# A change to a kernel

A Trainium2 kernel in raw Bass. Each change is traced through the code before it is run; then its result is given, and at the end why.

## The inputs

From the reference program:

~~~python
kernel_name = 'mk_adaln_ffn_d1_seqx_r2_1dd338'
~~~

The reference program's inputs, by name, type and shape:

~~~text
x: float32 [4, 1024, 512]
cond_512: float32 [4, 256]
L0_cond_W: float32 [1536, 512]
L0_cond_b: float32 [512]
L0_ffn_w1: float32 [2048, 512]
L0_ffn_b1: float32 [2048]
L0_ffn_w2: float32 [512, 2048]
L0_ffn_b2: float32 [512]
~~~

## The kernel

This version passes the check below. Parts that the changes do not touch are left out, as marked.

~~~python
from contextlib import ExitStack
import concourse.bass as bass
from concourse import mybir
ALU = mybir.AluOpType
ACT = mybir.ActivationFunctionType
AX = mybir.AxisListType
F32 = mybir.dt.float32
F32R = mybir.dt.float32r
BF16 = mybir.dt.bfloat16
I32 = mybir.dt.int32
I16 = mybir.dt.int16
I8 = mybir.dt.int8
U8 = mybir.dt.uint8
P = 128
TB = 512
EPS = 1e-8
LOWEST = -3.0e38
INT_EDGE = 2.0 ** 31
BANKS = 8
CONDB_AT, B1_AT = 64, 128
def adaln_quantized_ffn(nc, x, cond, cond_w, cond_b, w1, b1, w2, b2, out):
    B, S, D = x.shape
    C = cond.shape[1]
    F = w1.shape[0]
    T = B * S
    NB = T // TB
    KD = D // P
    FT = F // P
    TJ = TB // P
    KC = 2 * KD
    CK = C // P
    Q = P // 4
    SLOTS = NB // 2
    FQ = FT // 4
    WC = 4 * D
# ... lines 36 to 43 stand in the diff
    spill = nc.dram_tensor("hidden_spill", [SLOTS, P, HB], F32, kind="Internal").ap()
    with ExitStack() as ctx:
        def sb(name, shape, dt=F32, stack=ctx):
            return stack.enter_context(nc.sbuf_tensor(name, shape, dt))
        def sem(name):
            return ctx.enter_context(nc.semaphore(name))
        ident = sb("ident", [P, P])
        ident_bf = sb("ident_bf", [P, P], BF16)
        ones_col = sb("ones_col", [P, 1])
        fold = sb("fold", [P, B])
        condb_col = sb("condb_col", [P, KD])
        b1_col = sb("b1_col", [P, FT])
        xsum = sb("xsum", [P, NB * KD])
        raw_max = sb("raw_max", [P, NB * KD])
        bias1 = sb("bias1", [P, KD, B])
        bias1_inv = sb("bias1_inv", [P, KD, B])
        top1 = sb("top1", [P, B, KD])
        col = sb("col", [P, 1])
        s_in = sb("s_in", [P, 1])
        s_in_inv = sb("s_in_inv", [P, 1])
        wmax = sb("wmax", [P, 2, 4])
        winv = sb("winv", [P, 2, 4])
        sw1 = sb("sw1", [P, FT])
        sw2 = sb("sw2", [P, KD])
        s1 = sb("s1", [P, FT])
        s1_inv = sb("s1_inv", [P, FT])
        qb1 = sb("qb1", [P, FT])
        qb1_t = sb("qb1_t", [P, FT])
        qb1_i = sb("qb1_i", [P, FT], I32)
        hmax = sb("hmax", [P, FT])
        htop = sb("htop", [P, FT])
        s_h = sb("s_h", [P, 1])
        s_h_inv = sb("s_h_inv", [P, 1])
        s_quant = sb("s_quant", [P, FT])
        s2_b = sb("s2_b", [P, D])
        b2_b = sb("b2_b", [P, D])
        steps = sb("steps", [P, 2, 4, TB], I16)
        w1_t = sb("w1_t", [P, FT, KD, P], BF16)
        w2_t = sb("w2_t", [P, FT, D], BF16)
# ... lines 83 to 99 stand in the diff
        b1_rows = rows[0:FT, C + P:C + 2 * P]
        bias_in = rows[:, 0:(KD + CK) * Q].rearrange("p (k q) -> p k q", q=Q)
        act_q = pool_r[:, :].bitcast(BF16)
        x_res = pool_r
        w_in = pool_q[:, :].rearrange("p (b c) -> p b c", b=2)
        hid_q = [w1_t[:, :, :, :].rearrange("p f k q -> p f (k q)"),
                 pool_q[:, :].bitcast(BF16).rearrange("p (f t) -> p f t", t=TB)]
        bias_parts = steps[:, 0, 0:2, :].bitcast(F32).rearrange("p a b -> p (a b)")
        diag = steps[:, 1, 3, :].bitcast(F32)[:, 0:P]
        b2_tmp = steps[:, 1, 0:2, :].bitcast(F32).rearrange("p a b -> p (a b)")
# ... lines 110 to 117 stand in the diff
        rows_landed = sem("rows_landed")
        b2_landed = sem("b2_landed")
        w_landed = [sem("w_landed0"), sem("w_landed1")]
        zeroed = sem("zeroed")
        ident_ready = sem("ident_ready")
        dve_step = sem("dve_step")
        cols_turned = sem("cols_turned")
        cw_hi_ready = sem("cw_hi_ready")
        cw_lo_ready = sem("cw_lo_ready")
        x_turned = sem("x_turned")
        hi_ready = sem("hi_ready")
        lo_ready = sem("lo_ready")
        rel_done = sem("rel_done")
        rel_taken = sem("rel_taken")
        winv_ready = sem("winv_ready")
        sw_ready = sem("sw_ready")
        w_steps_ready = sem("w_steps_ready")
        w_bf_ready = sem("w_bf_ready")
        w_turned = sem("w_turned")
        cols_taken = sem("cols_taken")
        mean_ready = sem("mean_ready")
        bias_done = sem("bias_done")
        parts_ready = sem("parts_ready")
        top_ready = sem("top_ready")
        top_spread = sem("top_spread")
        last_peaked = sem("last_peaked")
        last_taken = sem("last_taken")
        s_in_ready = sem("s_in_ready")
        act_steps_ready = sem("act_steps_ready")
# ... lines 147 to 150 left out
        sw2_copied = sem("sw2_copied")
# ... lines 152 to 155 left out
        xres_landed = [sem("xres_landed0"), sem("xres_landed1")]
# ... lines 157 to 160 left out
        y_done = sem("y_done")
        y_taken = sem("y_taken")
        sums_ready = sem("sums_ready")
        stored = [sem("stored0"), sem("stored1")]
        last_pieces = [(j, bank[TJ + j], slice(0, D)) for j in range(TJ - 1)]
        last_pieces += [(TJ - 1, bank[BANKS - 1], slice(0, D // 2)), (TJ - 1, bank[0], slice(D // 2, D))]
        block = ctx.enter_context(nc.Block())
# ... lines 168 to 176 stand in the diff
                if chunks is w1_chunks:
                    dst = dst.rearrange("p (j d) -> p j d", j=4)
                    src = src.rearrange("a p j d -> (a p) j d")
# ... lines 180 to 228 stand in the diff
                    sp.wait_ge(spilled[par], 16 + 16 * FQ * it)
                    for q in range(FQ):
                        sp.wait_ge(h_taken, BANKS + FT * n + 4 * (q + 1))
                        sp.dma_start(
                            spill[bass.ds(n, 1), :, q * 4 * TB:(q + 1) * 4 * TB].rearrange("a p c -> (a p) c"),
                            hidden[:, bass.ds(n * HB + q * 4 * TB, 4 * TB)]).then_inc(spilled[par], 16)
# ... lines 235 to 241 stand in the diff
                sp.wait_ge(reloaded[par], 16 + 16 * FQ * it)
                for q in range(FQ):
                    sp.wait_ge(hid_ready, 2 + FQ * n + q + 1)
                    sp.dma_start(
                        hidden[:, bass.ds(n * HB + q * 4 * TB, 4 * TB)],
                        spill[bass.ds(n, 1), :, q * 4 * TB:(q + 1) * 4 * TB].rearrange("a p c -> (a p) c")
# ... lines 248 to 255 stand in the diff
                for par in range(2):
                    n = 2 * it + par
# ... lines 258 to 272 stand in the diff
            sp.wait_ge(stored[1], 16 * (SLOTS - 1 + len(last_pieces)))
        @block.gpsimd
        def _(pool):
            pool.memset(ident[:, :], 0.0).then_inc(zeroed, 1)
            pool.memset(ident_bf[:, :], 0.0).then_inc(zeroed, 1)
            pool.wait_ge(zeroed, 2)
# ... lines 279 to 338 stand in the diff
                               start=(k < 4), stop=(k >= KC - 4))
# ... lines 340 to 346 stand in the diff
                mm = pe.matmul(XT[3][:, k * B:(k + 1) * B], bias_parts[:, k * P:(k + 1) * P], fold[:, :],
# ... lines 348 to 366 stand in the diff
            def product1(n, ft):
                pe.wait_ge(h_taken, FT * n + ft + 1)
                for k in range(KD):
                    mm = pe.matmul(bank[ft % BANKS][:, :], w1_t[:, ft, k, :],
                                   act_q[:, bass.ds(n * (KD * TB) + k * TB, TB)],
                                   start=(k == 0), stop=(k == KD - 1))
                mm.then_inc(h_done, 1)
            pe.wait_ge(h_taken, BANKS)
# ... lines 375 to 381 stand in the diff
            for k in range(1, KD):
                pe.wait_ge(first_act_ready, k + 2)
                for ft in range(BANKS):
                    mm = pe.matmul(bank[ft][:, :], w1_t[:, ft, k, :], act_q[:, k * TB:(k + 1) * TB],
                                   start=False, stop=(k == KD - 1))
                    if k == KD - 1:
                        mm.then_inc(h_done, 1)
            for ft in range(BANKS, FT):
                product1(0, ft)
            for blocks in ((1, SLOTS), (SLOTS, NB)):
                with pe.Fori(*blocks) as n:
                    pe.wait_ge(act_q_ready, 1 + n + 1)
                    for ft in range(FT):
                        product1(n, ft)
            pe.wait_ge(h_taken, FT * (NB - 1) + BANKS + 11)
            pe.wait_ge(w_turned, 16 * NB)
            keep_warm(6, w2_t[:, 0, :], bank[2])
            spread_top(2)
            keep_warm(5, w2_t[:, 0, :], bank[2])
            pe.sem_inc(y_done, 1)
            def product2(n, par, tiles, first=False):
                for ft in range(FT):
                    if first and 0 < ft < 4:
                        pe.wait_ge(first_hid_ready, ft + 2)
                    elif not (first and ft == 0) and ft % 4 == 0:
                        pe.wait_ge(hid_ready, 2 + FQ * n + ft // 4 + 1)
                    for j in tiles:
                        if first and ft == 0 and j % 2 == 0:
                            pe.wait_ge(first_hid_ready, j // 2 + 1)
                        mm = pe.matmul(bank[TJ * par + j][:, :], hid_q[par][:, ft, j * P:(j + 1) * P],
                                       w2_t[:, ft, :], start=(ft == 0), stop=(ft == FT - 1))
                mm.then_inc(y_done, 1)
            for n in range(2):
                pe.wait_ge(y_taken, n + 1)
                product2(n, n, range(TJ), first=(n == 0))
            with pe.Fori(1, NB // 2 - 1) as it:
                for par in range(2):
                    pe.wait_ge(y_taken, 2 * it + par + 1)
                    product2(2 * it + par, par, range(TJ))
            pe.wait_ge(y_taken, NB - 2 + 1)
            product2(NB - 2, 0, range(TJ))
            pe.wait_ge(y_taken, NB - 1 + 1)
            for i, (j, y_bank, cols) in enumerate(last_pieces):
                if i == TJ:
                    pe.wait_ge(y_taken, NB + 1)
                for ft in range(FT):
                    if i == 0 and ft % 4 == 0:
                        pe.wait_ge(hid_ready, 2 + FQ * (NB - 1) + ft // 4 + 1)
                    mm = pe.matmul(y_bank[:, cols], hid_q[1][:, ft, j * P:(j + 1) * P], w2_t[:, ft, cols],
                                   start=(ft == 0), stop=(ft == FT - 1))
# ... lines 432 to 473 stand in the diff
            act_steps = steps_u8[:, 0:KD * TB]
            def quantize_act(n, b):
                act.wait_ge(act_q_ready, 1 + n)
                for k in range(KD):
                    ins = act.activation(act_steps[:, k * TB:(k + 1) * TB],
                                         raw[:, bass.ds((n * KD + k) * TB, TB)], ACT.Identity,
                                         scale=s_in_inv[:, 0:1], bias=bias1_inv[:, k, bass.ds(b, 1)])
                ins.then_inc(act_steps_ready, 1)
                act.wait_ge(act_steps_ready, SLOTS + 1 + n + 1)
                act.activation(act_q[:, bass.ds(n * (KD * TB), KD * TB)], act_steps, ACT.Copy
                               ).then_inc(act_q_ready, 1)
            quantize_act(1, 0)
            with act.Fori(1, B) as b:
                for par in range(2):
                    quantize_act(2 * b + par, b)
            def quantize_hidden(n, slot, q):
                act.wait_ge(hid_ready, FQ * n + q + 1)
                for f in range(4):
                    ft = 4 * q + f
                    ins = act.activation(steps[:, q % 2, f, :], hidden[:, bass.ds(slot * HB + ft * TB, TB)],
                                         ACT.Copy, scale=s_quant[:, ft:ft + 1])
                ins.then_inc(steps_ready, 1)
            act.wait_ge(s_h_ready, 1)
            act.activation(s_quant[:, :], s1[:, :], ACT.Copy, scale=s_h_inv[:, 0:1]).then_inc(s_quant_ready, 1)
            act.wait_ge(s_quant_ready, 1)
            act.sem_inc(steps_ready, 1)
# ... lines 500 to 503 left out
            with act.Fori(2, SLOTS) as slot:
                for q in range(FQ):
                    quantize_hidden(slot, slot, q)
            with act.Fori(0, SLOTS // 2) as it:
                for par in range(2):
                    slot = 2 * it + par
                    act.wait_ge(reloaded[par], 16 + 16 * FQ * (it + 1))
                    for q in range(FQ):
                        quantize_hidden(SLOTS + slot, slot, q)
        @block.vector
        def _(dve):
            done = [0]
            def step(ins):
                done[0] += 1
                ins.then_inc(dve_step, 1)
                dve.wait_ge(dve_step, done[0])
            def mark(ins):
# ... lines 521 to 610 stand in the diff
                                      ).then_inc(mean_ready, 1)
# ... lines 612 to 625 stand in the diff
                all_tops = XT[0][:, 0:P]
                step(dve.tensor_scalar(all_tops, all_tops, 1.0 / 255.0, EPS / 255.0, ALU.mult, ALU.max,
# ... lines 628 to 634 stand in the diff
            for i, (k, cols) in enumerate([(0, slice(0, HALF)), (0, slice(HALF, TB))]
                                          + [(k, slice(0, TB)) for k in range(1, KD)]):
                at = slice(k * TB + cols.start, k * TB + cols.stop)
                step(dve.tensor_scalar(steps[:, 1, k, cols], raw[:, at], bias1[:, k, 0:1],
                                       s_in_inv[:, 0:1], ALU.add, ALU.mult))
                dve.tensor_scalar(act_q[:, at], steps[:, 1, k, cols], 0.0, 255.0,
                                  ALU.max, ALU.min).then_inc(first_act_ready, 1)
                if i == 0:
                    dve.wait_ge(last_taken, 1)
                    dve.sem_inc(h_taken, BANKS)
                if i == 1:
                    dve.tensor_scalar(bias1_inv[:, :, :], bias1[:, :, :], s_in_inv[:, 0:1], None, ALU.mult
                                      ).then_inc(s_in_ready, 1)
            dve.sem_inc(act_steps_ready, 1)
            def rounded(value, as_int, kept):
                step(dve.tensor_copy(as_int, value))
                step(dve.tensor_scalar(kept, value, -INT_EDGE, INT_EDGE, ALU.max, ALU.min))
                step(dve.tensor_tensor(value, value, kept, ALU.subtract))
                step(dve.tensor_tensor(value, value, as_int, ALU.add))
            step(dve.tensor_scalar(s1[:, :], sw1[:, :], s_in[:, 0:1], None, ALU.mult))
# ... lines 655 to 657 left out
            def take_h(n, slot, spill_wait):
                if spill_wait is None:
                    dve.wait_ge(act_steps_ready, 1 + SLOTS * slot)
                else:
                    dve.wait_ge(*spill_wait)
                dve.wait_ge(h_taken, BANKS + FT * n)
                for ft in range(FT):
                    dve.wait_ge(h_done, FT * n + ft + 1)
                    dve.tensor_scalar(hidden[:, bass.ds(slot * HB + ft * TB, TB)], bank[ft % BANKS][:, :],
                                      qb1[:, ft:ft + 1], hmax[:, ft:ft + 1], ALU.add, ALU.max,
                                      accum_out=hmax[:, ft:ft + 1]).then_inc(h_taken, 1)
# ... lines 669 to 671 left out
            dve.wait_ge(sw2_copied, 1)
            step(dve.reciprocal(b2_tmp, s2_b[:, :]))
            step(dve.tensor_tensor(b2_b[:, :], b2_b[:, :], b2_tmp, ALU.mult))
            with dve.Fori(0, SLOTS // 2) as it:
                for par in range(2):
                    slot = 2 * it + par
                    take_h(SLOTS + slot, slot, (spilled[par], 16 + 16 * FQ * (it + 1)))
            dve.wait_ge(h_taken, BANKS + FT * NB)
# ... lines 680 to 682 left out
            dve.sem_inc(s_h_ready, 1)
            dve.sem_inc(hid_ready, 2)
# ... lines 685 to 691 left out
            def finish_last():
                for i, (j, y_bank, cols) in enumerate(last_pieces):
# ... lines 694 to 696 left out
                    dve.tensor_tensor(xs, xs, y, ALU.add).then_inc(y_taken, 1)
            def finish(n, par, slot, landed, casts=()):
                xs = [x_res[:, bass.ds(slot * WC + j * D, D)] for j in range(TJ)]
                ys = [bank[TJ * par + j][:, :] for j in range(TJ)]
                dve.wait_ge(xres_landed[par], landed)
                for j in range(TJ):
                    dve.tensor_tensor(xs[j], xs[j], b2_b[:, :], ALU.add).then_inc(sums_ready, 1)
                dve.wait_ge(y_done, n + 2)
                for j in range(TJ):
                    dve.tensor_tensor(ys[j], ys[j], s2_b[:, :], ALU.mult).then_inc(sums_ready, 1)
                for q in casts:
                    cast_hidden(n + 2, q, par)
                for j in range(TJ):
                    dve.wait_ge(sums_ready, 2 * TJ * n + TJ + j + 1)
                    ins = dve.tensor_tensor(xs[j], xs[j], ys[j], ALU.add)
                ins.then_inc(y_taken, 1)
            dve.sem_inc(y_taken, 1)
# ... lines 714 to 719 left out
            dve.sem_inc(hid_ready, 1)
# ... lines 721 to 725 left out
            dve.sem_inc(y_taken, 1)
# ... lines 727 to 739 left out
            dve.wait_ge(xres_landed[1], 16 * SLOTS)
# ... lines 741 to 743 left out
            dve.wait_ge(dve_step, x_summed)
# ... lines 745 to 766 left out
~~~

## The check

Each version is built for the chip and then run in the instruction-level simulator with its race detector on. The run must end, and the outputs must be finite and agree with the reference within bounds. A version can fail by a data race, a semaphore race, a deadlock, NaN or inf, wrong values, a read of memory that it has not written, or a refusal by the build. The simulator fills memory that was never written with NaN and refuses most reads of bytes that still belong to an earlier tile. The race detector takes semaphore waits and drains, with what follows from them, as order. Queue order serves between TensorE's matmuls and transposes, except in the row-tile case below; on another engine it does not order a compute instruction's write after an earlier compute instruction's read, whatever the distance. It also counts as data races, when nothing orders them, two engines on one PSUM bank and 32-partition quadrant, reads included; two matmuls from different row tiles of one tiling mode into one bank and quadrant; and two Pool instructions in which different Q7 cores both read or both write the same 16 partitions, the cores being counted from each operand's start partition. A wait on an engine's compute instruction covers its earlier compute instructions. Most reads of SBUF or PSUM bytes last written under another tensor's name are refused, padding included.

## Change 1, to the kernel above

~~~diff
--- before.py
+++ after.py
@@ -36,8 +36,14 @@
     HALF = TB // 2
     HB = FT * TB
     assert S == 2 * TB and D == TB and F == WC and NB == 2 * B == 2 * KD and NB % 4 == 0
-    x_blocks = x.rearrange("b s d -> (b s) d").rearrange("(n p j) d -> n p (j d)", p=P, j=TJ)
-    out_blocks = out.rearrange("b s d -> (b s) d").rearrange("(n p j) d -> n p (j d)", p=P, j=TJ)
+    R = 32
+    CG = P // R
+    TQ = TB // R
+    assert CG == KD
+    x_blocks = x.rearrange("b s d -> (b s) d").rearrange("(n j p) d -> n p j d", p=P, j=TJ)
+    x_squares = x.rearrange("b s d -> (b s) d").rearrange("(n q i) (c e) -> n c i q e", q=TQ, i=R, c=CG)
+    out_blocks = out.rearrange("b s d -> (b s) d").rearrange("(n j p) d -> n p j d", p=P, j=TJ)
+    cw_turned = cond_w.rearrange("(g p k) o -> g p k o", p=P, k=KD)
     cw_rows = cond_w.rearrange("(k p) o -> p k o", p=P)
     w1_chunks = w1.rearrange("(c j p) d -> c p j d", p=P, j=4)
     w2_chunks = w2.rearrange("(c p) f -> c p f", p=P)
@@ -83,17 +89,19 @@
         pool_r = sb("pool_r", [P, NB * 1024])
         pool_q = sb("pool_q", [P, 2 * WC])
         with ExitStack() as first:
-            x_in = sb("x_in", [P, 2, TJ, D], F32, first)
+            x_in = sb("x_in", [P, 2, TJ * D], F32, first)
             x_hi = sb("x_hi", [P, 2, KD, TB], F32R, first)
             x_lo = sb("x_lo", [P, 2, KD, TB], F32R, first)
             cw_hi = sb("cw_hi", [P, KD, D], F32R, first)
             cw_lo = sb("cw_lo", [P, KD, D], F32R, first)
         hidden = sb("hidden", [P, SLOTS * HB])
         raw = hidden[:, 2 * HB:4 * HB]
+        x_t = raw[:, (NB - 1) * KD * TB:NB * KD * TB].rearrange("p (k t) -> p k t", k=KD)
         cw_in = pool_r[:, 0:KD * D].rearrange("p (k o) -> p k o", k=KD)
         cw_rest = pool_r[:, KD * D:3 * KD * D].rearrange("p (k o) -> p k o", k=KC)
         w_steps = pool_r[:, 3 * KD * D:3 * KD * D + WC // 4].bitcast(I8)
-        w_bf = pool_r[:, 3 * KD * D + WC // 4:3 * KD * D + WC // 4 + WC // 2].bitcast(BF16)
+        w_bf = [pool_r[:, 3 * KD * D + WC // 4:3 * KD * D + WC // 4 + WC // 2].bitcast(BF16),
+                pool_r[:, 0:WC // 2].bitcast(BF16)]
         rows = pool_r[:, 15 * WC // 4:4 * WC]
         cond_rows = rows[0:B, 0:C].rearrange("b (k p) -> b k p", k=CK)
         condb_rows = rows[0:KD, C:C + P]
@@ -110,8 +118,8 @@
         steps_u8 = steps[:, :, :, :].bitcast(U8).rearrange("p a b t -> p (a b t)")
         bank = [ctx.enter_context(nc.psum_tensor(f"bank{i}", [P, 512], F32)) for i in range(BANKS)]
         XT = bank[0:4]
-        REL = bank[4:6]
-        x0_landed = sem("x0_landed")
+        REL = bank[4:8]
+        x0_landed = [sem(f"x0_landed{j}") for j in range(TJ)]
         x_landed = [sem("x_landed0"), sem("x_landed1")]
         cw_landed = [sem(f"cw_landed{k}") for k in range(KD)]
         rest_landed = sem("rest_landed")
@@ -168,9 +176,9 @@
         @block.sync
         def _(sp):
             def load_x(n, par):
-                sp.dma_start(x_in[:, par, :, :].rearrange("p j d -> p (j d)"),
-                             x_blocks[bass.ds(n, 1), :, :].rearrange("a p c -> (a p) c")
-                             ).then_inc(x_landed[par], 16)
+                for c in range(CG):
+                    sp.dma_start(x_in[c * R:(c + 1) * R, par, :].rearrange("i (q e) -> i q e", q=TQ),
+                                 x_squares[n, c, :, :, :]).then_inc(x_landed[par], 16)
             def load_w(chunks, n, par):
                 dst = w_in[:, par, :]
                 src = chunks[bass.ds(n, 1)]
@@ -180,49 +188,40 @@
                 else:
                     src = src.rearrange("a p f -> (a p) f")
                 sp.dma_start(dst, src).then_inc(w_landed[par], 16)
-            def load_half(h, landed):
-                half = slice(h * TJ // 2, (h + 1) * TJ // 2)
-                sp.dma_start(x_in[:, 0, half, :].rearrange("p j d -> p (j d)"),
-                             x_blocks[0, :, half.start * D:half.stop * D]).then_inc(landed, 16)
-            def load_cw(chunks):
-                for k in chunks:
-                    sp.dma_start(cw_in[:, k, :], cw_rows[:, k, :]).then_inc(cw_landed[k], 16)
-            load_half(0, x0_landed)
-            load_cw(range(KD // 2))
-            load_half(1, x_landed[0])
-            sp.dma_start(cond_rows, cond.rearrange("b (k p) -> b k p", p=P)).then_inc(rows_landed, 16)
-            sp.dma_start(condb_rows, cond_b.rearrange("(k p) -> k p", p=P)).then_inc(rows_landed, 16)
-            sp.dma_start(b1_rows, b1.rearrange("(k p) -> k p", p=P)).then_inc(rows_landed, 16)
-            load_cw(range(KD // 2, KD))
-            load_x(1, 1)
+            for j in range(TJ):
+                sp.dma_start(x_in[:, 0, j * D:(j + 1) * D], x_blocks[0, :, j, :]).then_inc(x0_landed[j], 16)
+            sp.dma_start(x_in[:, 1, :].rearrange("p (j d) -> p j d", d=D), x_blocks[1]).then_inc(x_landed[1], 16)
             load_w(w1_chunks, 0, 0)
-            load_w(w1_chunks, 1, 1)
             for par in range(2):
                 sp.sem_inc(spilled[par], 16)
                 sp.sem_inc(reloaded[par], 16)
             def turn_w(n):
-                sp.wait_ge(w_bf_ready, 1 + n + 1)
+                sp.wait_ge(w_bf_ready, n + 1)
                 if n < KD:
                     dst = w1_t[:, 4 * n:4 * n + 4, :, :].rearrange("p f k q -> p (f k) q")
                 else:
                     dst = w2_t[:, :, (n - KD) * P:(n - KD + 1) * P]
-                sp.dma_start_transpose(dst, w_bf).then_inc(w_turned, 16)
-            for n in range(2):
-                sp.wait_ge(x_turned, KD * (n + 1))
-                load_x(n + 2, n)
-                sp.wait_ge(w_steps_ready, 4 * (n + 1))
-                load_w(w1_chunks, n + 2, n)
-                if n == 1:
-                    sp.dma_start(cw_rest, cw_rows[:, KD:3 * KD, :]).then_inc(rest_landed, 16)
+                sp.dma_start_transpose(dst, w_bf[n % 2]).then_inc(w_turned, 16)
+            sp.wait_ge(x_turned, KD)
+            load_x(2, 0)
+            load_w(w1_chunks, 1, 1)
+            for n in range(NB):
+                if n + 3 < NB:
+                    sp.wait_ge(x_turned, KD * (n + 2))
+                    load_x(n + 3, (n + 1) % 2)
+                if n + 2 < NB:
+                    sp.wait_ge(w_steps_ready, 4 * (n + 1))
+                    if n + 2 < KD:
+                        load_w(w1_chunks, n + 2, n % 2)
+                    else:
+                        load_w(w2_chunks, n + 2 - KD, n % 2)
+                turn_w(n)
+                if n == 2:
+                    sp.dma_start(cw_rest[:, 0:KD, :], cw_turned[1]).then_inc(rest_landed, 16)
+                if n == 3:
+                    sp.dma_start(cw_rest[:, KD:KC, :], cw_rows[:, 2 * KD:3 * KD, :]).then_inc(rest_landed, 16)
+                if n == 5:
                     sp.dma_start(b2_b[:, :], b2.partition_broadcast(P)).then_inc(b2_landed, 16)
-                turn_w(n)
-            for n in range(2, NB):
-                if n + 2 < NB:
-                    sp.wait_ge(x_turned, KD * (n + 1))
-                    load_x(n + 2, n % 2)
-                    sp.wait_ge(w_steps_ready, 4 * (n + 1))
-                    load_w(w2_chunks, n - 2, n % 2)
-                turn_w(n)
             with sp.Fori(0, SLOTS // 2) as it:
                 for par in range(2):
                     n = 2 * it + par
@@ -235,7 +234,8 @@
             for i in range(SLOTS):
                 sp.wait_ge(h_done, FT * (2 * i + 2))
                 sp.wait_ge(xres_landed[i % 2], 16 * (i // 2))
-                sp.dma_start(x_res[:, i * WC:(i + 1) * WC], x_blocks[i + SLOTS]).then_inc(xres_landed[i % 2], 16)
+                sp.dma_start(x_res[:, i * WC:(i + 1) * WC].rearrange("p (j d) -> p j d", d=D), x_blocks[i + SLOTS]
+                             ).then_inc(xres_landed[i % 2], 16)
             for par in range(2):
                 sp.wait_ge(spilled[par], 16 + 16 * FQ * SLOTS // 2)
             def reload(n, it, par):
@@ -248,8 +248,9 @@
                     ).then_inc(reloaded[par], 16)
             def store(n, slot, blk, par):
                 sp.wait_ge(y_taken, 2 + n + 1)
-                sp.dma_start(out_blocks[bass.ds(blk, 1), :, :].rearrange("a p c -> (a p) c"),
-                             x_res[:, bass.ds(slot * WC, WC)]).then_inc(stored[par], 16)
+                sp.dma_start(out_blocks[bass.ds(blk, 1), :, :, :].rearrange("a p j d -> (a p) j d"),
+                             x_res[:, bass.ds(slot * WC, WC)].rearrange("p (j d) -> p j d", d=D)
+                             ).then_inc(stored[par], 16)
             with sp.Fori(0, SLOTS // 2) as it:
                 for par in range(2):
                     reload(2 * it + par, it, par)
@@ -258,15 +259,15 @@
                     store(n, n, n + SLOTS, par)
                     sp.wait_ge(stored[par], 16 * (it + 1))
                     sp.wait_ge(xres_landed[par], 16 * (SLOTS // 2 + it))
-                    sp.dma_start(x_res[:, bass.ds(n * WC, WC)],
-                                 x_blocks[bass.ds(n, 1), :, :].rearrange("a p c -> (a p) c")
+                    sp.dma_start(x_res[:, bass.ds(n * WC, WC)].rearrange("p (j d) -> p j d", d=D),
+                                 x_blocks[bass.ds(n, 1), :, :, :].rearrange("a p j d -> (a p) j d")
                                  ).then_inc(xres_landed[par], 16)
             for n in range(SLOTS - 1):
                 store(n + SLOTS, n, n, n % 2)
             n = SLOTS - 1
             for i, (j, _, cols) in enumerate(last_pieces):
                 sp.wait_ge(y_taken, 2 + NB - 1 + i + 1)
-                sp.dma_start(out_blocks[n, :, j * D + cols.start:j * D + cols.stop],
+                sp.dma_start(out_blocks[n, :, j, cols],
                              x_res[:, n * WC + j * D + cols.start:n * WC + j * D + cols.stop]
                              ).then_inc(stored[1], 16)
             sp.wait_ge(stored[0], 16 * SLOTS)
@@ -279,60 +280,81 @@
             for m in (ident, ident_bf):
                 pool.affine_select(out=m[:, :], in_=m[:, :], compare_op=ALU.not_equal, fill=1.0, base=0,
                                    pattern=[[-1, P]], channel_multiplier=1).then_inc(ident_ready, 1)
+            for n in range(2, NB):
+                for k in range(KD):
+                    pool.wait_ge(hi_ready, KD * n + k + 1)
+                    pool.tensor_tensor(x_lo[:, n % 2, k, :], x_t[:, k, :], x_hi[:, n % 2, k, :].bitcast(F32),
+                                       ALU.subtract).then_inc(lo_ready, 1)
         @block.tensor
         def _(pe):
             pe.wait_ge(ident_ready, 2)
             def keep_warm(products, moving, free_bank):
                 for _ in range(products):
                     pe.matmul(free_bank[:, 0:moving.shape[-1]], ident_bf[:, :], moving, start=True, stop=True)
-            def turn_x(n, it, par):
-                pe.wait_ge(x_landed[par], 16 * (it + 1))
-                for k in range(KD):
-                    pe.wait_ge(lo_ready, KD * (n - 1) + k + 1)
-                    for j in range(TJ):
-                        mm = pe.transpose(XT[k][:, j * P:(j + 1) * P], x_in[:, par, j, k * P:(k + 1) * P],
-                                          ident[:, :])
-                    mm.then_inc(x_turned, 1)
-            def relation(n, par, ot):
-                pe.wait_ge(rel_taken, KD * n + ot + 1)
+            def turned_by_pe(n, j, k):
+                return pe.transpose(XT[k][:, j * P:(j + 1) * P],
+                                    x_in[:, n, j * D:(j + 1) * D].rearrange("p (r k) -> p k r", k=KD)[:, k, :],
+                                    ident[:, :])
+            def product(n, k, ot, w, v):
+                return pe.matmul(REL[ot][:, :], w[:, k, ot * P:(ot + 1) * P], v[:, n % 2, k, :],
+                                 start=(k == 0 and w is cw_hi and v is x_hi),
+                                 stop=(k == KD - 1 and w is cw_lo))
+            def relation(n, ot):
+                pe.wait_ge(rel_taken, KD * (n - 1) + ot + 1)
                 for k in range(KD):
                     if ot == 0:
                         pe.wait_ge(lo_ready, KD * n + k + 1)
-                        pe.wait_ge(cw_lo_ready, k + 1)
-                    for m, (w, v) in enumerate(((cw_hi, x_hi), (cw_hi, x_lo), (cw_lo, x_hi))):
-                        mm = pe.matmul(REL[ot % 2][:, :], w[:, k, ot * P:(ot + 1) * P], v[:, par, k, :],
-                                       start=(k == 0 and m == 0), stop=(k == KD - 1 and m == 2))
+                    for w, v in ((cw_hi, x_hi), (cw_hi, x_lo), (cw_lo, x_hi)):
+                        mm = product(n, k, ot, w, v)
                 mm.then_inc(rel_done, 1)
-            for h, landed in enumerate((x0_landed, x_landed[0])):
-                keep_warm((20, 9)[h], ident_bf[:, :], REL[0])
-                pe.wait_ge(landed, 16)
+            keep_warm(26, ident_bf[:, :], REL[0])
+            for j in range(TJ):
+                pe.wait_ge(x0_landed[j], 16)
                 for k in range(KD):
-                    for j in range(h * TJ // 2, (h + 1) * TJ // 2):
-                        mm = pe.transpose(XT[k][:, j * P:(j + 1) * P], x_in[:, 0, j, k * P:(k + 1) * P],
-                                          ident[:, :])
-                    if h == 1:
+                    mm = turned_by_pe(0, j, k)
+                    if j == TJ - 1:
                         mm.then_inc(x_turned, 1)
+                keep_warm(3, ident_bf[:, :], REL[1])
+            for k in range(KD - 1):
+                pe.wait_ge(cw_hi_ready, k + 1)
+                pe.wait_ge(hi_ready, k + 1)
+                for ot in range(KD):
+                    product(0, k, ot, cw_hi, x_hi)
+                pe.wait_ge(cw_lo_ready, k + 1)
+                for ot in range(KD):
+                    product(0, k, ot, cw_lo, x_hi)
+                pe.wait_ge(lo_ready, k + 1)
+                for ot in range(KD):
+                    product(0, k, ot, cw_hi, x_lo)
             pe.wait_ge(rows_landed, 48)
-            turned = bank[7]
+            turned = bank[0]
             for k in range(CK):
                 pe.transpose(turned[:, k * B:(k + 1) * B], cond_rows[:, k, :], ident[0:B, 0:B])
             pe.transpose(turned[:, CONDB_AT:CONDB_AT + KD], condb_rows, ident[0:KD, 0:KD])
             pe.transpose(turned[:, B1_AT:B1_AT + FT], b1_rows, ident[0:FT, 0:FT]).then_inc(cols_turned, 1)
-            with pe.Fori(0, NB // 2 - 1) as it:
-                for par in range(2):
-                    n = 2 * it + par
-                    relation(n, par, 0)
-                    turn_x(n + 1, it + par, 1 - par)
-                    for ot in range(1, KD):
-                        relation(n, par, ot)
-            n = NB - 2
-            relation(n, 0, 0)
-            turn_x(n + 1, NB // 2 - 1, 1)
-            for ot in range(1, KD):
-                relation(n, 0, ot)
+            k = KD - 1
+            pe.wait_ge(cw_hi_ready, KD)
+            pe.wait_ge(hi_ready, KD)
+            for ot in range(KD):
+                product(0, k, ot, cw_hi, x_hi)
+            pe.wait_ge(lo_ready, KD)
+            pe.wait_ge(cw_lo_ready, KD)
+            for ot in range(KD):
+                product(0, k, ot, cw_hi, x_lo)
+                product(0, k, ot, cw_lo, x_hi).then_inc(rel_done, 1)
+                if ot == 0:
+                    pe.wait_ge(x_landed[1], 16)
+                    pe.wait_ge(cols_taken, 1)
+                    for kk in range(KD):
+                        for j in range(TJ):
+                            mm = turned_by_pe(1, j, kk)
+                        mm.then_inc(x_turned, 1)
+            for n in range(1, NB - 1):
+                for ot in range(KD):
+                    relation(n, ot)
             pe.wait_ge(mean_ready, 2)
             pe.wait_ge(lo_ready, KD * (NB - 1) + 1)
-            pe.wait_ge(rest_landed, 16)
+            pe.wait_ge(rest_landed, 32)
             for k in range(KC):
                 v = bias_in[:, k if k < KD else KD + (k - KD) % CK, :]
                 mm = pe.matmul(XT[0][(k % 4) * Q:(k % 4 + 1) * Q, :], v, cw_rest[:, k, :],
@@ -340,7 +362,7 @@
             mm.then_inc(bias_done, 1)
             n = NB - 1
             for ot in range(2):
-                relation(n, 1, ot)
+                relation(n, ot)
             pe.wait_ge(lo_ready, KD * NB)
             pe.wait_ge(parts_ready, 1)
             for k in range(KD):
@@ -348,19 +370,19 @@
                                start=True, stop=True)
             mm.then_inc(bias_done, 1)
             for ot in range(2, KD):
-                relation(n, 1, ot)
+                relation(n, ot)
             def spread_top(count):
                 pe.wait_ge(top_ready, count)
                 pe.matmul(XT[0][:, 0:P], ones_col[:, 0:1].to_broadcast([P, P]), diag, start=True, stop=True
                           ).then_inc(top_spread, 1)
             warm_w1 = w1_t[:, 0, :, :].rearrange("p k q -> p (k q)")
-            pe.wait_ge(cols_taken, 1)
+            pe.wait_ge(rel_taken, NB * KD - 1)
             pe.wait_ge(w_turned, 16 * KD)
             keep_warm(4, warm_w1, bank[6])
             spread_top(1)
             pe.wait_ge(sw_ready, NB)
             for k in range(KD):
-                mm = pe.matmul(bank[BANKS - 1][:, k * P:(k + 1) * P], sw2[:, k:k + 1].to_broadcast([P, P]),
+                mm = pe.matmul(bank[3][:, k * P:(k + 1) * P], sw2[:, k:k + 1].to_broadcast([P, P]),
                                ident[:, :], start=True, stop=True)
             mm.then_inc(sw2_spread, 1)
             keep_warm(1, warm_w1, bank[6])
@@ -375,7 +397,7 @@
             for h in range(2):
                 pe.wait_ge(first_act_ready, h + 1)
                 for ft in range(BANKS):
-                    if h == 0 and ft == BANKS - 1:
+                    if h == 0 and ft == 3:
                         pe.wait_ge(sw2_copied, 1)
                     pe.matmul(bank[ft][:, h * HALF:(h + 1) * HALF], w1_t[:, ft, 0, :],
                               act_q[:, h * HALF:(h + 1) * HALF], start=(h == 0), stop=False)
@@ -432,42 +454,43 @@
                 mm.then_inc(y_done, 1)
         @block.scalar
         def _(act):
-            def take_hi(n, par, chunks=range(KD)):
-                for k in chunks:
-                    act.wait_ge(x_turned, KD * n + k + 1)
-                    act.activation(x_hi[:, par, k, :], XT[k][:, :], ACT.Copy,
-                                   accum_out=xsum[:, bass.ds(n * KD + k, 1)]).then_inc(hi_ready, 1)
-            def quantize_w(n, par, w2_rows):
+            def take_hi(n, k):
+                act.wait_ge(x_turned, KD * n + k + 1)
+                act.activation(x_hi[:, n % 2, k, :], XT[k][:, :] if n < 2 else x_t[:, k, :],
+                               ACT.Copy, accum_out=xsum[:, n * KD + k:n * KD + k + 1]).then_inc(hi_ready, 1)
+            def quantize_w(n, w2_rows):
                 act.wait_ge(winv_ready, n + 1)
-                act.wait_ge(w_bf_ready, 1 + n)
+                act.wait_ge(w_bf_ready, n)
                 for j in range(4):
-                    s = 0 if w2_rows else j
-                    act.activation(w_steps[:, j * D:(j + 1) * D], w_in[:, par, j * D:(j + 1) * D], ACT.Copy,
-                                   scale=winv[:, par, s:s + 1]).then_inc(w_steps_ready, 1)
+                    t = 0 if w2_rows else j
+                    act.activation(w_steps[:, j * D:(j + 1) * D], w_in[:, n % 2, j * D:(j + 1) * D], ACT.Copy,
+                                   scale=winv[:, n % 2, t:t + 1]).then_inc(w_steps_ready, 1)
+                act.wait_ge(w_steps_ready, 4 * (n + 1))
+                if n >= 2:
+                    act.wait_ge(w_turned, 16 * (n - 1))
+                if n == 1:
+                    act.wait_ge(cw_lo_ready, KD)
+                act.activation(w_bf[n % 2], w_steps, ACT.Copy).then_inc(w_bf_ready, 1)
             act.sem_inc(act_q_ready, 2)
             act.sem_inc(act_steps_ready, SLOTS + 1)
-            def take_cw(k):
+            for k in range(KD):
+                act.dma_start(cw_in[:, k, :], cw_turned[0, :, k, :]).then_inc(cw_landed[k], 16)
+            act.dma_start(cond_rows, cond.rearrange("b (k p) -> b k p", p=P)).then_inc(rows_landed, 16)
+            act.dma_start(condb_rows, cond_b.rearrange("(k p) -> k p", p=P)).then_inc(rows_landed, 16)
+            act.dma_start(b1_rows, b1.rearrange("(k p) -> k p", p=P)).then_inc(rows_landed, 16)
+            for k in range(KD):
                 act.wait_ge(cw_landed[k], 16)
                 act.activation(cw_hi[:, k, :], cw_in[:, k, :], ACT.Copy).then_inc(cw_hi_ready, 1)
-            for k in range(KD // 2):
-                take_cw(k)
-            take_hi(0, 0, range(KD // 2))
-            for k in range(KD // 2, KD):
-                take_cw(k)
-                take_hi(0, 0, [k])
-            with act.Fori(0, KD // 2) as it:
-                for par in range(2):
-                    n = 2 * it + par
-                    take_hi(n + 1, 1 - par)
-                    quantize_w(n, par, False)
-            for n in range(KD, NB):
+                take_hi(0, k)
+            for n in range(NB):
                 if n + 1 < NB:
-                    take_hi(n + 1, (n + 1) % 2)
-                quantize_w(n, n % 2, True)
+                    for k in range(KD):
+                        take_hi(n + 1, k)
+                quantize_w(n, n >= KD)
             act.wait_ge(last_peaked, 1)
-            act.activation(raw[:, (NB * KD - 1) * TB:NB * KD * TB], REL[1][:, :], ACT.Copy).then_inc(last_taken, 1)
+            act.activation(raw[:, (NB * KD - 1) * TB:NB * KD * TB], REL[KD - 1][:, :], ACT.Copy).then_inc(last_taken, 1)
             act.wait_ge(sw2_spread, 1)
-            act.activation(s2_b[:, :], bank[BANKS - 1][:, :], ACT.Copy).then_inc(sw2_copied, 1)
+            act.activation(s2_b[:, :], bank[3][:, :], ACT.Copy).then_inc(sw2_copied, 1)
             act.wait_ge(last_taken, 1)
             act.wait_ge(s_in_ready, 1)
             act.wait_ge(w_turned, 16 * NB)
@@ -521,90 +544,64 @@
                 done[0] += 1
                 ins.then_inc(dve_step, 1)
                 return done[0]
-            def take_lo(n, par, chunks=range(KD)):
-                for k in chunks:
-                    dve.wait_ge(hi_ready, KD * n + k + 1)
-                    dve.tensor_tensor(x_lo[:, par, k, :], XT[k][:, :], x_hi[:, par, k, :].bitcast(F32),
-                                      ALU.subtract).then_inc(lo_ready, 1)
+            def take_lo(n, k):
+                dve.wait_ge(hi_ready, KD * n + k + 1)
+                dve.tensor_tensor(x_lo[:, n, k, :], XT[k][:, :], x_hi[:, n, k, :].bitcast(F32),
+                                  ALU.subtract).then_inc(lo_ready, 1)
+            def turn_x(n):
+                dve.wait_ge(x_landed[n % 2], 16 * (CG * (n // 2) + n % 2))
+                dve.wait_ge(rel_done, KD * (n - 1))
+                squares = x_in[:, n % 2, :].rearrange("p (q r k) -> p k q r", q=TQ, k=KD)
+                for k in range(KD):
+                    if n > 2:
+                        dve.wait_ge(lo_ready, KD * (n - 1) + k + 1)
+                    dve.transpose(x_t[:, k, :].rearrange("p (q i) -> p q i", i=R),
+                                  squares[:, k, :, :]).then_inc(x_turned, 1)
             def take_relation(n, ot):
                 dve.wait_ge(rel_done, KD * n + ot + 1)
-                dve.tensor_scalar(raw[:, bass.ds((n * KD + ot) * TB, TB)], REL[ot % 2][:, :], 1.0, None,
-                                  ALU.mult, ALU.max, accum_out=raw_max[:, bass.ds(n * KD + ot, 1)]
+                dve.tensor_scalar(raw[:, (n * KD + ot) * TB:(n * KD + ot + 1) * TB], REL[ot][:, :], 1.0, None,
+                                  ALU.mult, ALU.max, accum_out=raw_max[:, n * KD + ot:n * KD + ot + 1]
                                   ).then_inc(rel_taken, 1)
-            def scale_w(n, it, par, w2_rows):
-                base = done[0] + 2 * n
+            def scale_w(n, w2_rows):
                 cols = 1 if w2_rows else 4
-                dve.wait_ge(w_landed[par], 16 * (it + 1))
-                dve.tensor_reduce(wmax[:, par, 0:cols], w_in[:, par, :].rearrange("p (j d) -> p j d", j=cols),
-                                  AX.X, ALU.max, apply_absolute_value=True).then_inc(dve_step, 1)
-                dve.wait_ge(dve_step, base + 1)
-                dve.tensor_scalar(wmax[:, par, 0:cols], wmax[:, par, 0:cols], EPS, 1.0 / 127.0, ALU.max, ALU.mult
-                                  ).then_inc(dve_step, 1)
-                dve.wait_ge(dve_step, base + 2)
-                dve.tensor_copy(sw2[:, bass.ds(n - KD, 1)] if w2_rows else sw1[:, bass.ds(4 * n, 4)],
+                par = n % 2
+                dve.wait_ge(w_landed[par], 16 * (n // 2 + 1))
+                step(dve.tensor_reduce(wmax[:, par, 0:cols], w_in[:, par, :].rearrange("p (j d) -> p j d", j=cols),
+                                       AX.X, ALU.max, apply_absolute_value=True))
+                step(dve.tensor_scalar(wmax[:, par, 0:cols], wmax[:, par, 0:cols], EPS, 1.0 / 127.0,
+                                       ALU.max, ALU.mult))
+                dve.tensor_copy(sw2[:, n - KD:n - KD + 1] if w2_rows else sw1[:, 4 * n:4 * n + 4],
                                 wmax[:, par, 0:cols]).then_inc(sw_ready, 1)
                 dve.reciprocal(winv[:, par, 0:cols], wmax[:, par, 0:cols]).then_inc(winv_ready, 1)
-            def cast_w(n):
-                dve.wait_ge(w_steps_ready, 4 * (n + 1))
-                dve.wait_ge(w_turned, 16 * n)
-                dve.tensor_copy(w_bf, w_steps).then_inc(w_bf_ready, 1)
             step(dve.memset(ones_col[:, :], 1.0))
             step(dve.memset(hmax[:, :], LOWEST))
             step(dve.memset(raw_max[:, :], LOWEST))
-            dve.sem_inc(rel_taken, 2)
-            dve.sem_inc(w_bf_ready, 1)
-            def take_cw_lo(k):
+            for k in range(KD):
                 dve.wait_ge(cw_landed[k], 16)
                 dve.wait_ge(cw_hi_ready, k + 1)
                 dve.tensor_tensor(cw_lo[:, k, :], cw_in[:, k, :], cw_hi[:, k, :].bitcast(F32), ALU.subtract
                                   ).then_inc(cw_lo_ready, 1)
-            for k in range(KD // 2):
-                take_cw_lo(k)
-            take_lo(0, 0, range(KD // 2))
-            for k in range(KD // 2, KD):
-                take_cw_lo(k)
-                take_lo(0, 0, [k])
+                take_lo(0, k)
             dve.wait_ge(ident_ready, 1)
             step(dve.tensor_reduce(fold[:, :], ident[:, :].rearrange("p (g q) -> p q g", q=Q)[:, 0:B, :],
                                    AX.X, ALU.add))
             dve.wait_ge(cols_turned, 1)
             step(dve.memset(rows[:, 0:(KD + CK) * Q], 0.0))
             step(dve.tensor_copy(bias_in[:, KD:KD + CK, 0:B],
-                                 bank[7][:, 0:CK * B].rearrange("p (k b) -> p k b", k=CK)))
-            step(dve.tensor_copy(condb_col[:, :], bank[7][:, CONDB_AT:CONDB_AT + KD]))
-            dve.tensor_copy(b1_col[:, :], bank[7][:, B1_AT:B1_AT + FT]).then_inc(cols_taken, 1)
-            def phase1_block(n, it, par, w2_rows, last, means=False):
-                if last:
-                    scale_w(n, it, par, w2_rows)
-                    dve.wait_ge(bias_done, 1)
-                    dve.tensor_copy(bias_parts, XT[0][:, :]).then_inc(parts_ready, 1)
-                    take_relation(n, 0)
-                else:
-                    take_relation(n, 0)
-                    scale_w(n, it, par, w2_rows)
-                    take_lo(n + 1, 1 - par, range(KD - 1))
-                take_relation(n, 1)
-                if not last:
-                    take_lo(n + 1, 1 - par, [KD - 1])
-                if last:
-                    cast_w(n)
-                    done[0] += 2 * NB
-                    dve.wait_ge(bias_done, 2)
-                    for k in range(KD):
-                        ins = dve.tensor_scalar(bias1[:, k, :], XT[3][:, k * B:(k + 1) * B],
-                                                condb_col[:, k:k + 1], None, ALU.add)
-                    step(ins)
-                take_relation(n, 2)
-                if not last:
-                    cast_w(n)
-                if last:
-                    dve.wait_ge(rel_taken, 2 + NB * KD - 1)
-                    step(dve.tensor_tensor(top1[:, :, :], by_batch[:, 0], by_batch[:, 1], ALU.max))
-                    step(dve.tensor_tensor(top1[:, :, :], top1[:, :, :],
-                                           bias1[:, :, :].rearrange("p k b -> p b k"), ALU.add))
-                    step(dve.tensor_reduce(col[:, :], top1[:, :, :], AX.XY, ALU.max))
-                    return
-                elif means:
+                                 bank[0][:, 0:CK * B].rearrange("p (k b) -> p k b", k=CK)))
+            step(dve.tensor_copy(condb_col[:, :], bank[0][:, CONDB_AT:CONDB_AT + KD]))
+            dve.tensor_copy(b1_col[:, :], bank[0][:, B1_AT:B1_AT + FT]).then_inc(cols_taken, 1)
+            for ot in range(KD):
+                take_relation(0, ot)
+                take_lo(1, ot)
+            for n in range(1, NB - 1):
+                turn_x(n + 1)
+                if n == 1:
+                    scale_w(0, False)
+                for ot in range(KD - 1):
+                    take_relation(n, ot)
+                scale_w(n, n >= KD)
+                if n == NB - 2:
                     halves = xsum[:, :].rearrange("p (b h k) -> p h k b", h=2, k=KD)
                     dve.wait_ge(hi_ready, NB * KD)
                     dve.tensor_tensor(bias_in[:, 0:KD, 0:B], halves[:, 0], halves[:, 1], ALU.add
@@ -612,14 +609,25 @@
                     dve.wait_ge(mean_ready, 1)
                     dve.tensor_scalar(bias_in[:, 0:KD, 0:B], bias_in[:, 0:KD, 0:B], 1.0 / S, None, ALU.mult
                                       ).then_inc(mean_ready, 1)
-                take_relation(n, 3)
+                take_relation(n, KD - 1)
             by_batch = raw_max[:, :].rearrange("p (b h k) -> p h b k", h=2, k=KD)
-            with dve.Fori(0, KD // 2) as it:
-                for par in range(2):
-                    phase1_block(2 * it + par, it, par, False, False)
-            for n in range(KD, NB - 1):
-                phase1_block(n, n // 2, n % 2, True, False, means=(n == NB - 2))
-            phase1_block(NB - 1, NB // 2 - 1, 1, True, True)
+            n = NB - 1
+            scale_w(n, True)
+            dve.wait_ge(bias_done, 1)
+            dve.tensor_copy(bias_parts, XT[0][:, :]).then_inc(parts_ready, 1)
+            take_relation(n, 0)
+            take_relation(n, 1)
+            dve.wait_ge(bias_done, 2)
+            for k in range(KD):
+                ins = dve.tensor_scalar(bias1[:, k, :], XT[3][:, k * B:(k + 1) * B],
+                                        condb_col[:, k:k + 1], None, ALU.add)
+            step(ins)
+            take_relation(n, 2)
+            dve.wait_ge(rel_taken, NB * KD - 1)
+            step(dve.tensor_tensor(top1[:, :, :], by_batch[:, 0], by_batch[:, 1], ALU.max))
+            step(dve.tensor_tensor(top1[:, :, :], top1[:, :, :],
+                                   bias1[:, :, :].rearrange("p k b -> p b k"), ALU.add))
+            step(dve.tensor_reduce(col[:, :], top1[:, :, :], AX.XY, ALU.max))
             def scale_of(count, scale, inverse):
                 dve.tensor_scalar(diag, ident[:, :], col[:, 0:1], None, ALU.mult).then_inc(top_ready, 1)
                 dve.wait_ge(top_spread, count)
@@ -628,7 +636,7 @@
                                        accum_out=scale[:, :]))
                 step(dve.reciprocal(inverse[:, :], scale[:, :]))
             dve.wait_ge(rel_done, NB * KD)
-            dve.tensor_scalar(bias_parts, REL[1][:, :], bias1[:, KD - 1, B - 1:B], col[:, 0:1],
+            dve.tensor_scalar(bias_parts, REL[KD - 1][:, :], bias1[:, KD - 1, B - 1:B], col[:, 0:1],
                               ALU.add, ALU.max, accum_out=col[:, :]).then_inc(last_peaked, 1)
             dve.wait_ge(last_peaked, 1)
             scale_of(1, s_in, s_in_inv)
~~~

### Trace

1. Hunks in order.
 - Views: `x_blocks` becomes token n·512+j·128+p. New `x_squares`, `cw_turned`, and R=32, CG=4, TQ=16.
 - `x_in` is flattened. `x_t` aliases the last block of `raw`. `w_bf` becomes two buffers, the second at `pool_r[:, 0:WC // 2]`.
 - REL grows to banks 4–7; `x0_landed` becomes a list.
 - SP: `load_x` by squares, a new load order, and `turn_w` waits of `n + 1`.
 - Residual load and store use the new views.
 - Pool: x_lo for n≥2.
 - PE: block 0 interleaved over four banks, `turned` moves to bank 0, block 1 is turned early, later blocks only do relation.
 - sw2 spread moves to bank 3.
 - ACT: cond_w DMAs, `take_hi`, and the `w_bf` cast.
 - DVE: `turn_x` for n≥2, straight-line phase 1.

2. Sizes. P=128, TB=D=512, KD=4, TJ=4, NB=8, B=4, SLOTS=4, F=WC=2048, FT=16, HB=8192, KC=8. `raw` is 2·HB = 16384 columns, and NB·KD·TB = 16384. So `x_t` is `raw` columns 14336–16383, where relation(7) later writes. SBUF growth is nil, since every new view aliases existing storage.

3. Feature order. For blocks 0 and 1, `turned_by_pe` takes `"p (r k) -> p k r"`, so chunk k holds features 4r+k at partition r. `cw_turned[0, p, k]` is row p·4+k, which matches. For n≥2, `x_squares` puts feature c·128+e on partition c·32+i, with token q·32+i at column q·128+e. `squares` splits "(q r k)" with q=16, r=32 and k=4, so e=4r+k. The 32×32 block transpose of chunk k, block q gives partition c·32+r, column q·32+i, feature c·128+4r+k = 4(c·32+r)+k. That agrees. `cw_rest[:, 0:KD]` uses `cw_turned[1]`, the mean half, matching xsum's order. The cond half keeps `cw_rows[2KD:3KD]`, matching cond_rows.

4. Token order within a block. Blocks 0 and 1 place token j·128+p at column j·128+p; blocks n≥2 place q·32+i in token order. The product2 output row p of tile j is token j·128+p, and x_res and out use "(n j p)". Consistent.

5. DVE transpose operands. Both are fp32 in SBUF, input [128,16,32] with step 4 in r, output [128,16,32]. The skill's DVE transpose works in 32×32 blocks. Each block is one q, so the shape is legal as far as is printed.

6. x_landed counts. For par 1, block 1 adds 16; block 3 adds 64, total 80. The wait for n=3 is 16·(4·1+1)=80. For n=7 it is 16·13=208, and 16+3·64=208. For par 0, n=2 waits 64 and n=6 waits 192. Could a wait pass on a later load's increments? `load_x(n+3)` on the same parity follows x_turned for block n+1, hence the earlier wait. Exact.

7. x_in overwrite. load_x(2,0) waits for x_turned KD, which PE block 0 raises at j=3 for each k; PE completes in order, so all reads are done. load_x(3,1) waits 8, and block 1's increments number 4. Then n=1 waits x_turned≥12 for load_x(4,0), after turn_x(2). Fine.

8. SP order against deadlock. At n=0 SP waits x_turned 8, then w_steps 4. PE turns block 1 after relation 0's ot 0, given `cols_taken` and lo_ready 4. ACT: quantize_w(0) follows take_hi(1,·), and winv comes from scale_w(0), placed after turn_x(2). turn_x(2) needs load_x(2), issued after x_turned 4 and before the n=0 waits, and rel_done 4. All reachable. At n=1 SP waits x_turned 12 from turn_x(2), then w_steps 8. ACT quantize_w(1) needs take_hi(2) and scale_w(1), and scale_w(1) follows take_relation(1,0..2). relation(1) needs lo_ready 8 and rel_taken. turn_x(3) needs the load issued at n=0. No cycle. At n=5 load_x is skipped (n+3<8 stops at n=4, which loads block 7).

9. x_t hazards. turn_x(3) rewrites x_t chunk k after `lo_ready >= 8+k+4+...`: KD·(n-1)+k+1 = 9+k. Pool's lo_ready for block 2 at k raises 8+k+1 = 9+k. Pool read x_t itself after hi_ready, so ACT's read is covered too. For n=2 the earlier x_t content is unwritten. Does lo_ready mix DVE and Pool increments? DVE raises blocks 0 and 1 (8 in all), Pool from 9 on. Pool first waits `hi_ready >= 9`; hi(2) follows x_turned 9, which turn_x(2) raises after take_lo(1,·) in DVE's queue, and take_lo's increments precede only by DVE order. A wait on an engine's compute instruction covers its earlier compute instructions, so ordering holds.

10. x_hi and x_lo reuse. ACT's take_hi(2) writes slot 0 that relation 0 read; turn_x(2) waited rel_done≥4, and x_turned 9 carries that. Pool gets it through hi_ready. For n=3, rel_done 8. Good. The last relation 0 increments rel_done once per ot, each after the last product of that ot. Covered.

11. XT banks. take_lo(1,ot) reads XT[k] written by PE block 1, which overwrote block 0's contents: PE waited lo_ready 4 for block 0, implying hi_ready 4, before `x_turned`. XT[0] also held `turned`.

12. Bank 0 as `turned`. PE transposes there after `rows_landed` in the k=3 prologue. The preceding loop waited lo_ready 1..3, so XT[0]'s ACT and DVE reads of chunk 0 are complete. DVE then reads bank 0 and raises cols_taken; block 1 waits cols_taken. DVE's order is take_lo(0,3), fold, then cols_turned; PE raises cols_turned before waiting on k=3. No cycle. ACT reads only XT[3] meanwhile.

13. REL banks. relation(n,ot) waits rel_taken ≥ 4(n-1)+ot+1; for n=1, ot=0 that is 1, raised by take_relation(0,0). For n=7, ot=3 it is 28. `keep_warm` to REL[0], REL[1] in PE order precedes start. Block 0 interleaves four open groups, each in its own bank, and `start` is only k==0 cw_hi·x_hi. stop: `k == KD - 1 and w is cw_lo`, the last product issued. Sound.

14. rows region. `rows` is `pool_r[:, 7680:8192]`; the three loads now come from ACT's queue, rows_landed 48. memset(rows) follows cols_turned. bias_in columns, (4+CK)·32, stay within rows. w_steps spans 6144–6655, w_bf[0] 6656–7679. No overlap.

15. w_bf[1] at 0–1023 aliases `cw_in` (0–2047). ACT's first write is n=1, behind `cw_lo_ready >= KD`, and ACT's own cw_in reads precede cw_hi_ready, which DVE waited on. cw_rest is 2048–6143, disjoint. act_q later overlays pool_r; ACT and DVE writers: DVE's first act_q write, at columns of bf16 0–2047 (fp32 0–1023), overlaps w_bf[1], which the last turn_w(7) DMA reads.

16. Is that write ordered after DMA 7? DVE's act_q write is in the s_in loop after scale_of(1), which waits top_spread 1. PE waits only `w_turned >= 16 * KD` = 64 before spread_top(1). The DMAs of blocks 5..7 may be in flight. Formerly w_bf sat at 6656–7679, far from block 0's act_q columns 0–1023, and ACT waits `w_turned, 16 * NB` before quantizing blocks 1 on. Does anything else hold DVE? PE's warm-up waits rel_taken, w_turned 64. DVE waits last_peaked, bias_done, rel_done 32. cast_w with its w_turned waits was removed from DVE. Block 7's cast on ACT follows take_hi and winv_ready 8, and ACT then does `last_peaked` work; the wait `last_taken` on DVE occurs only after the i=0 write (`if i == 0`). Thus DVE's first write to act_q[0:256] has no wait on w_turned 128 (n=7 reader of w_bf[1]), nor on ACT's cast of w_bf[1] at n=7.

17. Could an indirect order exist? `cast` n=7 on ACT waits w_turned ≥ 96, but DVE learns of ACT only via hi_ready 32, which precedes quantize_w(6) and (7). PE's sw_ready wait is on DVE. DVE's `first_act_ready` write follows steps that wait dve_step alone. The lines 110–117, which stand in the diff, are definitions. No edge to transposes 5 or 7, nor to ACT's write at n=7, is visible; w_turned 64 covers DMAs 0–3 only.

18. Other places. sw2 in bank 3: bias1 read XT[3] before top_ready, so closed; PE h=0 ft=3 waits sw2_copied. `steps` and bias_parts hold their old waits. Removing rel_taken's 2-offset matches 31 at `NB * KD - 1`.

19. Forecast: the double buffer's second half lies under act_q's first block, and DVE's write there lacks an order after ACT's cast and transpose DMA 7. The detector should report a data race; wrong w2_t values could follow, but the race is met first.

Verdict before the run: it fails with a data race (chance of passing: 14 in 100).

### Result

The version failed with a semaphore race.

~~~text
SemaphoreRace: Activation (I-2047) waits for semaphore $130 w_turned >= 16, which can be met by SP (I-76) (incremented it to 16) and also by SP (I-85) (incremented it to 32): on hardware the wait may pass after either.
~~~

## Trying a fix

Activation's `act.wait_ge(w_turned, 16 * (n - 1))` at n=2 asks for 16, meaning transpose 0. SP raises $130 to 16 with transpose 0 (I-76) and to 32 with transpose 1 (I-85). `turn_w(1)` waits only for `w_bf_ready` 2, and ACT's cast 1 has no `w_turned` wait, so both transposes can be in flight and partial increments can mix. The removed `cast_w` wait of `16 * n` kept them apart. SP must order each transpose's increments after the previous one's; its own wait also serves the later ACT waits and PE's 64 and keeps both buffers. The same missing wait leaves the fault of steps 16 and 17: DVE's first `act_q` write lies on `w_bf[1]`, so DVE needs `w_turned` 128 first.

~~~diff
--- before.py
+++ after.py
@@ -202,4 +202,5 @@
                 else:
                     dst = w2_t[:, :, (n - KD) * P:(n - KD + 1) * P]
+                sp.wait_ge(w_turned, 16 * n)
                 sp.dma_start_transpose(dst, w_bf[n % 2]).then_inc(w_turned, 16)
             sp.wait_ge(x_turned, KD)
@@ -641,4 +642,5 @@
             dve.wait_ge(last_peaked, 1)
             scale_of(1, s_in, s_in_inv)
+            dve.wait_ge(w_turned, 16 * NB)
             for i, (k, cols) in enumerate([(0, slice(0, HALF)), (0, slice(HALF, TB))]
                                           + [(k, slice(0, TB)) for k in range(1, KD)]):
~~~

Each later increment of `w_turned` now follows the increments that every earlier wait counted, so 16 can only mean transpose 0. DVE's wait for 128 equals 8·16 and also covers ACT's cast 7, through `w_bf_ready` 8. No cycle arises: cast 7 precedes ACT's `last_peaked` wait, and SP needs nothing later from DVE. What remains is a second fault in the reordered first phase that the early stop hid. Chance of passing: 80 in 100.

The patched version passed the check.

The run confirms the two waits together; neither was tested alone, and the patched version was not run on a chip. By the printed lines SP's wait cures the semaphore race and DVE's wait orders the first `act_q` write; both buffers stay, so a cast can still overlap the other buffer's transpose. Two transposes can no longer overlap, and DVE holds block 0's `act_q` for all eight. The forecast's "What remains is a second fault" overstates a risk: the check found none. Its "The same missing wait leaves the fault" is also wrong: the last wait in `cast_w` was for 16·7 = 112, which leaves out transpose 7, so the second fault comes from where `w_bf[1]` was placed. "SP must order" is too strict: one semaphore for each buffer would order transpose n+2's increments after transpose n's through ACT's cast.

## Why change 1 failed

Where a wait has to prove a DMA's increment, an increment that the wait did not count is safe only if ordered after the wait or after the increments it counted. The Trainium skill's page on DMA gives the reason: a DMA's 16 counts engine completions, so two DMAs in flight on one semaphore can mix. Before the change, DVE's wait in `cast_w` gave that order.

A run on the chip can give wrong values: ACT could overwrite `w_bf[0]` before transpose 0 has read it.

The trace in hindsight. No step asked which DMAs could raise `w_turned` to a waited value. Step 8 followed SP only for deadlock, and step 17 said "w_turned 64 covers DMAs 0–3 only", treating a shared count as completion in issue order. ACT waits for 48 before its n=4 cast, so transpose 4 could run beside transpose 3 and help fill that 64. Reading `act.wait_ge(w_turned, 16 * (n - 1))` against `turn_w`, whose only wait was `w_bf_ready`, would have shown two in flight. Step 16 noted that `cast_w` was removed but used it only for DVE's order. Step 19 and the verdict therefore forecast a data race, which is not the fault reported.

By the printed lines steps 16 and 17 also name a real fault, which no run reported because the semaphore race came first: `w_bf[1]` at columns 0 to 1023 lies under act_q's first block. In the patched version it still lies there, and DVE's wait for 128 orders the first write after transpose 7.

To carry over. When a change removes a wait between DMAs that raise one semaphore, as where one buffer becomes two, check whether that wait also ordered their increments. Then check whether each wait below the full total can be met by an increment that it did not count and that is ordered neither after the wait nor after the increments it counted.
